# A change to a kernel

A Trainium2 kernel in raw Bass. Each change is traced through the code before it is run; then its result is given, and at the end why.

## The inputs

The reference program's inputs, by name, type and shape:

~~~text
x: float32 [3125, 32]
src: int32 [53125]
dst: int32 [53125]
edge_type_86: int32 [53125]
edge_weight: float32 [53125]
L0_gnn_weight: float32 [16, 32, 32]
L0_gnn_w_comp: float32 [86, 16]
L0_gnn_self_loop_weight: float32 [32, 32]
L0_gnn_A1_w: float32 [32, 32]
L0_gnn_A1_b: float32 [32]
L0_gnn_A2_w: float32 [32, 32]
L0_gnn_A2_b: float32 [32]
L0_gnn_rel_emb: float32 [86, 32]
~~~

## The kernel

This version passes the check below. Parts that the changes do not touch are left out, as marked.

~~~python
from collections import namedtuple
from contextlib import ExitStack
import numpy as np
import concourse.bass as bass
import concourse.mybir as mybir
from concourse.alu_op_type import AluOpType as ALU
F32 = mybir.dt.float32
BF16 = mybir.dt.bfloat16
I32 = mybir.dt.int32
U32 = mybir.dt.uint32
ACT = mybir.ActivationFunctionType
AX = mybir.AxisListType.X
P = 128
D = 32
NB = 16
EPS = 1e-5
SLOTS = 25
PARTS = (8, 7, 10)
WIDE = max(PARTS)
LEFT = PARTS[0] + PARTS[1]
BANKS = (slice(0, LEFT), slice(LEFT, SLOTS))
GC = 4
KT = NB * D // P
BPT = P // D
KEY = 4096
RECIP, SHIFT = 5243, 17
LW = D + 2
MW = WIDE * LW
TERMS = 3
SRCW = P + D
TABW = 3 * D
There = namedtuple("There", "ahead new turn weigh spread count")
def graph_kernel(nc, x, src, dst, etype, weight, bases, w_comp, self_w, a1_w, a1_b, a2_w, a2_b, rel_emb, out):
    N, E, R = x.shape[0], src.shape[0], w_comp.shape[0]
    ROWS = N // SLOTS
    PAD = N
    assert N == ROWS * SLOTS and ROWS < P
    CH = -(-E // (P * GC)) * GC
    GROUPS = CH // GC
    NBLK = 4
    BR = CH // NBLK
    FULL = E // P
    TAIL = E - FULL * P
    LASTROWS = FULL - (NBLK - 1) * BR
    assert CH == BR * NBLK and LASTROWS == BR - 1 and GROUPS % 4 == 0
    NT = -(-SLOTS // 4)
    TAB_CUTS = (0, 3, 5, NT)
    PIECES = len(TAB_CUTS) - 1
    SQ = 5
    QS = SLOTS // SQ
    src_tab = nc.dram_tensor("src_tab", [P * SLOTS, SRCW], F32).ap()
    dst_tab = nc.dram_tensor("dst_tab", [P * SLOTS, D], F32).ap()
    self_tab = nc.dram_tensor("self_tab", [P * SLOTS, D], F32).ap()
    x1_tab = nc.dram_tensor("x1_tab", [P * SLOTS, LW], F32).ap()
    chunk_tab = nc.dram_tensor("chunk_tab", [CH, 2 * P], F32).ap()
    type_tab = nc.dram_tensor("type_tab", [CH, P], BF16).ap()
    ctx = ExitStack()
    with ctx:
        def sb(name, shape, dt=F32):
            return ctx.enter_context(nc.sbuf_tensor(name, shape, dt))
        def sem(name):
            return ctx.enter_context(nc.semaphore(name))
        def need(eng, s, n):
            if not (isinstance(n, int) and n <= 0):
                eng.wait_ge(s, n)
        ident_i = sb("ident_i", [P, P], I32)
        ident = sb("ident", [P, P])
        iota_k = sb("iota_k", [P, 3 * P])
# ... lines 69 to 88 left out
        scratch = sb("scratch", [P, 4, 2 * CH])
# ... lines 90 to 92 left out
        k_all = sb("k_all", [P, 2, CH])
        lo_all = sb("lo_all", [P, 2, CH])
# ... lines 95 to 99 left out
        comp_p = sb("comp_p", [R, 3, NB], BF16)
        base_w = sb("base_w", [P, KT, D])
        w_raw = sb("w_raw", [D, 3, D])
        prod_w = sb("prod_w", [P, 4, TABW])
        bias_t = sb("bias_t", [P, 2, D])
        xT = sb("xT", [P, NT, P])
        dst_rows = sb("dst_rows", [P, SLOTS, D])
        self_rows = sb("self_rows", [P, SLOTS, D])
        stage = [sb(f"stage{i}", [P, 2, 2 * GC], U32) for i in range(2)]
        types_b = [sb(f"types_b{i}", [R, GC * P], BF16) for i in range(2)]
        type_hot = [sb(f"type_hot{i}", [R, GC * P], BF16) for i in range(2)]
        gx = [sb(f"gx{i}", [P, GC, SRCW]) for i in range(2)]
        gy = [sb(f"gy{i}", [P, GC, D]) for i in range(2)]
        compT = [sb(f"compT{i}", [3 * NB, GC * P], BF16) for i in range(2)]
        xsT = [sb(f"xsT{i}", [P, GC * P]) for i in range(2)]
        z_rows = sb("z_rows", [P, SLOTS * 2 * P])
        z = [z_rows[:, i * KT * GC * P:(i + 1) * KT * GC * P].rearrange("p (k e) -> p k e", k=KT) for i in range(2)]
        rows = z_rows[:, :].rearrange("p (s e) -> p s e", s=SLOTS)
        msgT = [sb(f"msgT{i}", [P, P]) for i in range(2)]
        yr = [sb(f"yr{i}", [P, GC, D]) for i in range(2)]
        prod = [sb(f"prod{i}", [P, GC, D]) for i in range(2)]
        score = [sb(f"score{i}", [P, GC]) for i in range(2)]
        score_r = [sb(f"score_r{i}", [P, GC]) for i in range(2)]
        att = [sb(f"att{i}", [P, GC]) for i in range(2)]
        row_hot = [sb(f"row_hot{i}", [P, GC, 3 * P], BF16) for i in range(2)]
        slot_hot = [sb(f"slot_hot{i}", [P, GC, MW], BF16) for i in range(2)]
        spread = [sb(f"spread{i}", [P, GC, TERMS, MW], BF16) for i in range(2)]
        wx = [sb(f"wx{i}", [P, GC, LW]) for i in range(2)]
        wx_rest = [sb(f"wx_rest{i}", [P, GC, LW]) for i in range(2)]
        wx_terms = [sb(f"wx_terms{i}", [P, GC, TERMS, LW], BF16) for i in range(2)]
        counts = sb("counts", [P, (CH + 1) * SLOTS])
        src_rows = counts[:, 0:SLOTS * SRCW].rearrange("p (s c) -> p s c", c=SRCW)
        chunk_no = sb("chunk_no", [P, CH])
        grew = [sb(f"grew{i}", [P, GC, SLOTS]) for i in range(2)]
        grew_at = [sb(f"grew_at{i}", [P, GC, SLOTS]) for i in range(2)]
        last_of = sb("last_of", [P, GC, SLOTS])
        last_f = sb("last_f", [P, SLOTS])
        last_chunk = sb("last_chunk", [P, SLOTS], U32)
        key_f = sb("key_f", [P, SLOTS])
        key_u = sb("key_u", [P, SLOTS], U32)
        last_src = sb("last_src", [P, SLOTS], U32)
        curr = sb("curr", [P, SLOTS, D])
        has_in = sb("has_in", [P, SLOTS])
        h0 = sb("h0", [P, SLOTS, D])
        h1 = sb("h1", [P, SLOTS, D])
        mean = sb("mean", [P, SLOTS])
        cen, sq = dst_rows, self_rows
        var = sb("var", [P, SLOTS])
        std = sb("std", [P, SLOTS])
        rstd = sb("rstd", [P, SLOTS])
        x1 = sb("x1", [P, SLOTS, LW])
        y_out = sb("y_out", [P, SLOTS, D])
        dst_stage = [sb(f"dst_stage{i}", [P, 2 * GC], U32) for i in range(2)]
        g1 = [gx[i][:, :, 0:LW] for i in range(2)]
        acc = ctx.enter_context(nc.psum_tensor("acc", [P, 2, 512], F32))
        sums = [acc[:, 0, 0:PARTS[0] * LW], acc[:, 0, PARTS[0] * LW:LEFT * LW], acc[:, 1, 0:PARTS[2] * LW]]
        rep_ps = ctx.enter_context(nc.psum_tensor("rep_ps", [P, 2, 512], F32))
        comp_ps = ctx.enter_context(nc.psum_tensor("comp_ps", [P, 512], F32))
        xs_ps = ctx.enter_context(nc.psum_tensor("xs_ps", [P, 512], F32))
        msgT_ps = ctx.enter_context(nc.psum_tensor("msgT_ps", [P, P], F32))
        rel_msg_ps = ctx.enter_context(nc.psum_tensor("rel_msg_ps", [P, 4, GC, D], F32))
# ... lines 161 to 215 left out
        term2_ready = sem("term2_ready")
        terms_ready = sem("terms_ready")
        dist_ready = sem("dist_ready")
        hot_ready = sem("hot_ready")
        slot_ready = sem("slot_ready")
        spread_ready = sem("spread_ready")
        scattered = sem("scattered")
        counted = sem("counted")
        grew_ready = sem("grew_ready")
        grew_at_ready = sem("grew_at_ready")
        last_kept = sem("last_kept")
        last_ready = sem("last_ready")
        rows_in = [sem(f"rows_in{i}") for i in range(QS)]
        last_src_ready = sem("last_src_ready")
        curr_in = [sem(f"curr_in{i}") for i in range(QS)]
        acc_read = sem("acc_read")
        var_ready = sem("var_ready")
        std_ready = sem("std_ready")
        x1_ready = sem("x1_ready")
        x1_stored = sem("x1_stored")
        staged1 = sem("staged1")
        gathered1 = [sem(f"gathered1{i}") for i in range(2)]
        slot_ready1 = sem("slot_ready1")
        dist_ready1 = sem("dist_ready1")
        wx_ready = sem("wx_ready")
        term1_ready1 = sem("term1_ready1")
        rest_ready1 = sem("rest_ready1")
        term2_ready1 = sem("term2_ready1")
        wx_terms_ready1 = sem("wx_terms_ready1")
        hot_ready1 = sem("hot_ready1")
        spread_ready1 = sem("spread_ready1")
        scattered1 = sem("scattered1")
        out_ready = sem("out_ready")
        out_stored = sem("out_stored")
        block = ctx.enter_context(nc.Block())
        def pairs(eng, first, last, step):
            with eng.Fori(first // 2, last // 2) as i:
                for b in range(2):
                    step(2 * i + b, b)
        def slots(eng, slot):
            def peeled(ts):
                for t in ts:
                    slot(t, t % 2, t // 2, There(t <= GROUPS - 2, t < GROUPS, 1 <= t <= GROUPS, 2 <= t <= GROUPS + 1,
                                                 3 <= t <= GROUPS + 2, 4 <= t <= GROUPS + 3))
            peeled(range(6))
            with eng.Fori(3, GROUPS // 2 - 1) as i:
                for b in range(2):
                    slot(2 * i + b, b, i, There(True, True, True, True, True, True))
            peeled(range(GROUPS - 2, GROUPS + 4))
        @block.sync
        def _(sp):
            nblk = "(b r) e -> r b e"
            def load_edges(tile, ap, s):
                full = ap[0:(NBLK - 1) * BR * P].rearrange("(b r e) -> r b e", r=BR, e=P)
                sp.dma_start(tile[:, 0:NBLK - 1, :], full).then_inc(s, 16)
                rest = ap[(NBLK - 1) * BR * P:FULL * P].rearrange("(r e) -> r e", e=P)
                sp.dma_start(tile[0:LASTROWS, NBLK - 1, :], rest).then_inc(s, 16)
                sp.dma_start(tile[LASTROWS:BR, NBLK - 1, 0:TAIL],
                             ap[FULL * P:E].rearrange("(r e) -> r e", r=1)).then_inc(s, 16)
            sp.wait_ge(x_padded, 1)
            sp.dma_start(x_sb[0:ROWS, :, :], x.rearrange("(r s) f -> r s f", s=SLOTS)).then_inc(x_loaded, 16)
            for a, w in enumerate((a1_w, a2_w, self_w)):
                sp.dma_start(w_raw[:, a, :], w).then_inc(par_loaded, 16)
            sp.dma_start(bias_t[:, 0, :], a1_b.rearrange("(r f) -> r f", r=1).to_broadcast([P, D])).then_inc(par_loaded, 16)
            sp.dma_start(bias_t[:, 1, :], a2_b.rearrange("(r f) -> r f", r=1).to_broadcast([P, D])).then_inc(par_loaded, 16)
            sp.wait_ge(edges_padded, 4)
            load_edges(src_n, src, idx_loaded)
            load_edges(dst_n, dst, idx_loaded)
            load_edges(typ_n, etype, typ_loaded)
            load_edges(wgt_n, weight, wgt_loaded)
            sp.dma_start(small_raw[:, 0:D], rel_emb).then_inc(small_loaded, 16)
            sp.dma_start(small_raw[:, D:D + NB], w_comp).then_inc(small_loaded, 16)
            sp.dma_start(base_w[:, :, :], bases.rearrange("b i o -> (b i) o").rearrange("(k m) o -> m k o", k=KT)
                         ).then_inc(base_loaded, 16)
            sp.wait_ge(typ_ready, 1)
            sp.dma_start(type_tab.rearrange(nblk, b=NBLK), typ_nb[:, :, :]).then_inc(types_stored, 16)
            sp.wait_ge(x_spread, BPT)
            def store_slots(tab, tile, ss, stored):
                sp.dma_start(tab.rearrange("(r s) f -> r s f", s=SLOTS)[:, ss, :], tile[:, ss, :]).then_inc(stored, 16)
            for first, last in zip(TAB_CUTS[:-1], TAB_CUTS[1:]):
                ss = slice(4 * first, min(4 * last, SLOTS))
                sp.wait_ge(tab_ready, last)
                store_slots(src_tab, src_rows, ss, src_stored)
                store_slots(dst_tab, dst_rows, ss, dst_stored)
            store_slots(self_tab, self_rows, slice(0, SLOTS), self_stored)
            sp.wait_ge(keys_ready, 1)
            sp.dma_start(chunk_tab.rearrange(nblk, b=NBLK), chunk_n[:, :, :]).then_inc(chunk_stored, 16)
            sp.wait_ge(types_stored, 16)
            def load_types(t, b):
                need(sp, type_hot_ready, t - 1)
                sp.dma_start(types_b[b][:, :],
                             type_tab[bass.ds(t * GC, GC), :].rearrange("(a c) e -> a (c e)", a=1).to_broadcast([R, GC * P])
                             ).then_inc(types_loaded[b], 16)
            load_types(0, 0)
            load_types(1, 1)
            pairs(sp, 2, GROUPS, load_types)
            for q in range(QS):
                ss = slice(q * SQ, (q + 1) * SQ)
                sp.wait_ge(x1_ready, q + 1)
                sp.dma_start(x1_tab.rearrange("(r s) f -> r s f", s=SLOTS)[:, ss, :], x1[:, ss, :]).then_inc(x1_stored, 16)
            for n, ss in enumerate(BANKS):
                sp.wait_ge(out_ready, n + 1)
                sp.dma_start(out.rearrange("(r s) f -> r s f", s=SLOTS)[:, ss, :], y_out[0:ROWS, ss, :]
                             ).then_inc(out_stored, 16)
            for s, n in ((types_stored, 1), (chunk_stored, 1), (src_stored, PIECES), (dst_stored, PIECES), (self_stored, 1),
                         (x1_stored, QS), (out_stored, 2)):
                sp.wait_ge(s, 16 * n)
        @block.gpsimd
        def _(pool):
# ... lines 325 to 327 left out
            g.iota(rep_i[:, :, :], [[1, NB], [0, D]], base=0, channel_multiplier=-1).then_inc(pool_const, 1)
            g.iota(iota_k[:, :], [[1, 3 * P]], base=0, channel_multiplier=0, **small).then_inc(pool_const, 1)
            g.iota(iota_lx[:, :, :], [[1, WIDE], [0, LW]], base=0, channel_multiplier=0, **small).then_inc(pool_const, 1)
            g.iota(chunk_no[:, :], [[1, CH]], base=0, channel_multiplier=0, **small).then_inc(pool_const, 1)
            g.iota(type_id[:, :], [[0, 1]], base=0, channel_multiplier=1, **small).then_inc(pool_const, 1)
            g.iota(node_id[:, :], [[1, SLOTS]], base=0, channel_multiplier=SLOTS, **small).then_inc(pool_const, 1)
# ... lines 334 to 340 left out
            g.tensor_tensor(chunk_n[:, :, P:2 * P], src_nf[:, :, :],
                            pos_key[0:BR, :].unsqueeze(1).to_broadcast([BR, NBLK, P]), ALU.add).then_inc(keys_ready, 1)
            pool.wait_ge(src_stored, 16 * PIECES)
            pool.wait_ge(dst_stored, 16 * PIECES)
            pool.wait_ge(idx_copied, 1)
            def in_pairs(stage_pair, gather):
                def pair(p, c, ahead=True):
                    gather(p, c, 0)
                    if ahead:
                        stage_pair(p + 1, 1 - c, p)
                    gather(p, c, 1)
# ... lines 352 to 358 left out
            def stage_pair0(p, c, done):
                for b in range(2):
                    need(pool, gathered[b], done * (32 * GC))
                g.tensor_copy(stage[c][:, :, :], idx_all[:, :, bass.ds(p * 2 * GC, 2 * GC)]).then_inc(staged, 1)
# ... lines 363 to 376 left out
            pool.wait_ge(self_stored, 16)
            pool.wait_ge(last_ready, 1)
            for s in range(SLOTS):
                g.indirect_dma_start(rows[:, s, :], None, chunk_tab,
                                     bass.IndirectOffsetOnAxis(last_chunk[:, s:s + 1], 0)).then_inc(rows_in[s // SQ], 16)
            for s in range(SLOTS):
                if s % SQ == 0:
                    pool.wait_ge(last_src_ready, s // SQ + 1)
                g.indirect_dma_start(curr[:, s, :], None, self_tab,
                                     bass.IndirectOffsetOnAxis(last_src[:, s:s + 1], 0)).then_inc(curr_in[s // SQ], 16)
            pool.wait_ge(x1_stored, 16 * QS)
            def stage_pair1(p, c, done):
                for b in range(2):
                    need(pool, gathered1[b], done * (16 * GC))
                g.tensor_copy(dst_stage[c][:, :], idx_all[:, 1, bass.ds(p * 2 * GC, 2 * GC)]).then_inc(staged1, 1)
            def gather1(p, c, b):
                t = 2 * p + b
                need(pool, wx_ready, t - 1)
                pool.wait_ge(staged1, p + 1)
                pool.sem_inc(turns, 1)
                for j in range(GC):
                    at = slice(b * GC + j, b * GC + j + 1)
                    g.indirect_dma_start(g1[b][:, j, :], None, x1_tab, bass.IndirectOffsetOnAxis(dst_stage[c][:, at], 0)
                                         ).then_inc(gathered1[b], 16)
            in_pairs(stage_pair1, gather1)
        @block.tensor
        def _(pe):
            te = nc.tensor
            def clear_sums():
                for h in range(2):
                    te.matmul(acc[:, h, :], zeros[:, :], zrow[:, :], start=True, stop=True)
# ... lines 408 to 416 left out
            for j in range(NT):
                ns = min(4, SLOTS - 4 * j)
                pe.wait_ge(xT_copied, 1 if j < 4 else 3)
                if j >= 2:
                    pe.wait_ge(tab_ready, j - 1)
                te.matmul(rep_ps[:, j % 2, 0:ns * TABW], xT[0:ns * D, j, :],
                          prod_w[0:ns * D, 0:ns, :].rearrange("p s c -> p (s c)"),
                          start=True, stop=True).then_inc(products_ready, 1)
            pe.wait_ge(nat_ready, 2)
            pe.wait_ge(wgt_loaded, 48)
            for ps, tile in ((acc[:, 0, :], src_nf[:, :, :]), (acc[:, 1, :], chunk_n[:, :, 0:P]),
                             (comp_ps[:, :], wgt_n[:, :, :])):
                for b in range(NBLK):
                    m = te.transpose(ps[:, b * BR:(b + 1) * BR], tile[:, b, :], ident[0:BR, 0:BR])
                m.then_inc(edges_turned, 1)
            pe.wait_ge(idx_copied, 1)
            clear_sums()
            pe.wait_ge(tab_ready, NT)
            pe.wait_ge(w_copied, 1)
            pe.wait_ge(parts_ready, 1)
            pe.wait_ge(base_loaded, 16)
            def look_up_comp(t, b):
                pe.wait_ge(type_hot_ready, t + 1)
                need(pe, comp_copied, t)
                te.matmul(comp_ps[0:3 * NB, :], comp_p[:, :, :].rearrange("r a c -> r (a c)"), type_hot[b][:, :],
                          start=True, stop=True).then_inc(comp_ready, 1)
            def turn_x(t, b, chunks, got):
                if chunks[0] == 0:
                    need(pe, xs_copied, t)
                    pe.wait_ge(gathered[b], got)
                for j in chunks:
                    m = te.transpose(xs_ps[:, j * P:(j + 1) * P], gx[b][:, j, 0:P], ident[:, :])
                if chunks[-1] == GC - 1:
                    m.then_inc(xs_ready, 1)
            def look_up_rel(t, b):
                need(pe, yr_ready, t)
                need(pe, value_ready, t - 2)
                for j in range(GC):
                    for a in range(3):
                        m = te.matmul(rel_ps[:, b, j, :], type_hot[b][:, j * P:(j + 1) * P], rel_p[:, a, :],
                                      start=(a == 0), stop=(a == 2))
                m.then_inc(rel_ready, 1)
            def repeat_comp(t, b, k):
                if k == 0:
                    pe.wait_ge(comp_copied, t + 1)
                need(pe, z_ready, t * KT + k - 1)
                te.matmul(rep_ps[:, k % 2, :], rep[:, k * P:(k + 1) * P], compT[b][:, :],
                          start=True, stop=True).then_inc(rep_ready, 1)
            def add_part(b, j, h):
                cols = PARTS[h] * LW
                for a in range(TERMS):
                    m = te.matmul(sums[h], row_hot[b][:, j, h * P:(h + 1) * P], spread[b][:, j, a, 0:cols],
                                  start=False, stop=True, skip_group_check=True)
                return m
            def scatter(t, b, j, hs):
                if hs[0] == 0:
                    if j % 2 == 0:
                        pe.wait_ge(hot_ready, 2 * t + (j // 2 + 1))
                    pe.wait_ge(spread_ready, t * GC + j + 1)
                    need(pe, counted, t * GC + j)
                for h in hs:
                    m = add_part(b, j, h)
                if hs[-1] == 2:
                    m.then_inc(scattered, 1)
            def messages(t, b, k):
                if k == 0:
                    pe.wait_ge(z_ready, (t + 1) * KT)
                    need(pe, msgT_copied, t)
                for j in range(GC):
                    m = te.matmul(msgT_ps[j * D:(j + 1) * D, :], base_w[:, k, :], z[b][:, k, j * P:(j + 1) * P],
                                  start=(k == 0), stop=(k == KT - 1))
                if k == KT - 1:
                    m.then_inc(msgT_ready, 1)
            def turn_messages(t, b):
                pe.wait_ge(msgT_copied, t + 1)
                te.transpose(msg_ps[:, b, :, :].rearrange("p c f -> p (c f)"), msgT[b][:, :], ident[:, :]
                             ).then_inc(msg_ready, 1)
            def slot(t, b, half, has):
                got = (half + 1 if b == 0 else half + 2) * (32 * GC)
                for j in range(GC):
                    if has.new:
                        repeat_comp(t, b, j)
                    if has.turn:
                        messages(t - 1, 1 - b, j)
                    if has.ahead and j == 1:
                        look_up_comp(t + 1, 1 - b)
                    if has.ahead and j >= 2:
                        turn_x(t + 1, 1 - b, (0, 1) if j == 2 else (2, 3), got)
                    if has.ahead and j == GC - 1:
                        look_up_rel(t + 1, 1 - b)
                    if has.spread:
                        scatter(t - 3, 1 - b, j, (0, 1))
                    if has.turn and j == GC - 1:
                        turn_messages(t - 1, 1 - b)
                    if has.spread:
                        scatter(t - 3, 1 - b, j, (2,))
            look_up_comp(0, 0)
            turn_x(0, 0, range(GC), 32 * GC)
            look_up_rel(0, 0)
            slots(pe, slot)
            pe.wait_ge(acc_read, 1)
            pe.wait_ge(counted, CH)
            clear_sums()
            def scatter1(t, b):
                pe.wait_ge(hot_ready1, t + 1)
                for j in range(GC):
                    pe.wait_ge(spread_ready1, t * GC + (j + 1))
                    for h in range(3):
                        m = add_part(b, j, h)
                    m.then_inc(scattered1, 1)
            pairs(pe, 0, GROUPS, scatter1)
        @block.scalar
        def _(act):
            sc = nc.scalar
            def copy_comp(t, b):
                act.wait_ge(comp_ready, t + 1)
                need(act, rep_ready, (t - 1) * KT)
                sc.activation(compT[b][:, :], comp_ps[0:3 * NB, :], ACT.Copy).then_inc(comp_copied, 1)
            def copy_xs(t, b):
                act.wait_ge(xs_ready, t + 1)
                need(act, z_ready, (t - 1) * KT)
                sc.activation(xsT[b][:, :], xs_ps[:, :], ACT.Copy).then_inc(xs_copied, 1)
            def count(t, j):
                c = t * GC + j
                act.wait_ge(scattered, c + 1)
                for h, ss in enumerate(BANKS):
                    n = ss.stop - ss.start
                    m = sc.activation(counts[:, bass.ds(c * SLOTS + (SLOTS + ss.start), n)].unsqueeze(2),
                                      acc[:, h, 0:n * LW].rearrange("p (l f) -> p l f", f=LW)[:, :, D:D + 1], ACT.Copy)
                m.then_inc(counted, 1)
            def attention(t, b):
                act.wait_ge(score_ready, t + 1)
                sc.activation(score_r[b][:, :], score[b][:, :], ACT.Relu, scale=float(D) ** -0.5).then_inc(relu_ready, 1)
                act.wait_ge(relu_ready, t + 1)
                need(act, value_ready, t - 1)
                sc.activation(att[b][:, :], score_r[b][:, :], ACT.Tanh).then_inc(att_ready, 1)
            def row_dists(t, b, chunks):
                if chunks[0] == 0:
                    need(act, scattered, (t - 1) * GC)
                for j in chunks:
                    m = sc.activation(row_hot[b][:, j, :], iota_k[:, :], ACT.Abs, bias=neg_k[:, 1, bass.ds(t * GC + j, 1)])
                m.then_inc(dist_ready, 1)
            def row_hots(t, b, n):
                act.wait_ge(dist_ready, 2 * t + (n + 1))
                js = slice(2 * n, 2 * n + 2)
                sc.activation(row_hot[b][:, js, :], row_hot[b][:, js, :], ACT.Relu, bias=ones[:, 0:1], scale=-1.0
                              ).then_inc(hot_ready, 1)
            def slot(t, b, half, has):
                if has.spread:
                    count(t - 3, 0)
                if has.weigh:
                    act.wait_ge(value_ready, t - 1)
                    need(act, spread_ready, (t - 3) * GC)
                    sc.activation(wx_terms[b][:, :, 0, 0:D], wx[b][:, :, 0:D], ACT.Copy).then_inc(term1_ready, 1)
                    row_dists(t - 2, b, (0, 1))
                if has.spread:
                    count(t - 3, 1)
                if has.new:
                    attention(t, b)
                if has.ahead:
                    copy_comp(t + 1, 1 - b)
                if has.weigh:
                    act.wait_ge(rest_ready, t - 1)
                    sc.activation(wx_terms[b][:, :, 1, 0:D], wx_rest[b][:, :, 0:D], ACT.Copy).then_inc(term2_ready, 1)
                    row_dists(t - 2, b, (2, 3))
                if has.spread:
                    count(t - 3, 2)
                if has.weigh:
                    row_hots(t - 2, b, 0)
                if has.turn:
                    act.wait_ge(msgT_ready, t)
                    need(act, msg_ready, t - 2)
                    sc.activation(msgT[1 - b][:, :], msgT_ps[:, :], ACT.Copy).then_inc(msgT_copied, 1)
                if has.ahead:
                    copy_xs(t + 1, 1 - b)
                if has.weigh:
                    row_hots(t - 2, b, 1)
                if has.spread:
                    count(t - 3, 3)
            act.wait_ge(x_turned, 4)
            sc.activation(xT[:, 0:4, :], xs_ps[:, :].rearrange("p (j e) -> p j e", j=4), ACT.Copy).then_inc(xT_copied, 1)
            act.wait_ge(x_turned, NT)
            rest = rel_msg_ps[:, :, :, :].rearrange("p a c f -> p (a c f)").rearrange("p (j e) -> p j e", j=4)
            sc.activation(xT[:, 4:NT - 1, :], rest[:, 0:NT - 5, :], ACT.Copy).then_inc(xT_copied, 1)
            sc.activation(xT[0:D, NT - 1, :], rest[0:D, NT - 5, :], ACT.Copy).then_inc(xT_copied, 1)
            for r in range(BPT):
                sc.activation(src_rows[:, :, r * D:(r + 1) * D], x_sb[:, :, :], ACT.Copy).then_inc(x_spread, 1)
            copy_comp(0, 0)
            act.wait_ge(neg_k_ready, 1)
            copy_xs(0, 0)
            slots(act, slot)
            def norm_root(n, ss):
                act.wait_ge(var_ready, n)
                sc.activation(std[:, ss], var[:, ss], ACT.Sqrt, bias=eps_t[:, 0:1], scale=1.0 / D).then_inc(std_ready, 1)
            for q in range(QS):
                norm_root(q + 1, slice(q * SQ, (q + 1) * SQ))
            def slot1(t, b):
                act.wait_ge(wx_ready, t + 1)
                need(act, spread_ready1, (t - 1) * GC)
                sc.activation(wx_terms[b][:, :, 0, :], wx[b][:, :, :], ACT.Copy).then_inc(term1_ready1, 1)
                need(act, scattered1, (t - 1) * GC)
                for j in range(GC):
                    m = sc.activation(row_hot[b][:, j, :], iota_k[:, :], ACT.Abs, bias=neg_k[:, 0, bass.ds(t * GC + j, 1)])
                m.then_inc(dist_ready1, 1)
                act.wait_ge(rest_ready1, t + 1)
                sc.activation(wx_terms[b][:, :, 1, :], wx_rest[b][:, :, :], ACT.Copy).then_inc(term2_ready1, 1)
                act.wait_ge(dist_ready1, t + 1)
                sc.activation(row_hot[b][:, :, :], row_hot[b][:, :, :], ACT.Relu, bias=ones[:, 0:1], scale=-1.0
                              ).then_inc(hot_ready1, 1)
            for t in range(2):
                slot1(t, t)
            pairs(act, 2, GROUPS, slot1)
            norm_root(QS + 1, BANKS[0])
            norm_root(QS + 2, BANKS[1])
        @block.vector
        def _(ve):
            v = nc.vector
            done = [0]
            def link(ins):
                done[0] += 1
                ins.then_inc(dve, 1)
                ve.wait_ge(dve, done[0])
            def slots_b(ap, n=D):
                return ap.unsqueeze(2).to_broadcast([P, ap.shape[1], n])
# ... lines 641 to 645 left out
            ve.wait_ge(pool_const, 1)
            v.tensor_scalar(ident[:, :], ident_i[:, :], 0.0, None, ALU.is_equal).then_inc(dve_const, 1)
            v.memset(zeros[:, :], 0.0)
            v.memset(zrow[:, :], 0.0)
# ... lines 650 to 677 left out
            for a in range(2):
                ve.wait_ge(edges_turned, a + 1)
                m = v.tensor_copy(idx_all[:, a, :], acc[:, a, 0:CH])
            m.then_inc(idx_copied, 1)
            ve.wait_ge(small_loaded, 32)
            link(v.tensor_copy(small_bf[:, 0, :], small_raw[:, :]))
            link(v.tensor_tensor(small_res[:, 0, :], small_raw[:, :], small_bf[:, 0, :], ALU.subtract))
            link(v.tensor_copy(small_bf[:, 1, :], small_res[:, 0, :]))
            link(v.tensor_tensor(small_res[:, 1, :], small_res[:, 0, :], small_bf[:, 1, :], ALU.subtract))
            link(v.tensor_copy(small_bf[:, 2, :], small_res[:, 1, :]))
            v.tensor_copy(rel_p[:, :, :], small_bf[:, :, 0:D])
            v.tensor_copy(comp_p[:, :, :], small_bf[:, :, D:D + NB]).then_inc(parts_ready, 1)
            ve.wait_ge(edges_turned, 3)
            v.tensor_copy(w_all[:, :], comp_ps[:, 0:CH]).then_inc(w_copied, 1)
            v.memset(last_f[:, :], 0.0)
            v.memset(has_in[:, :], 0.0)
            def type_one_hot(t, b, got):
                ve.wait_ge(types_loaded[b], got)
                need(ve, rel_ready, t - 1)
                v.tensor_scalar(type_hot[b][:, :], types_b[b][:, :], type_id[0:R, 0:1], None,
                                ALU.is_equal).then_inc(type_hot_ready, 1)
            type_one_hot(0, 0, 16)
            link(v.tensor_copy(n_f[:, :, :], idx_all[:, :, :]))
            link(v.tensor_scalar(q_i[:, :, :], n_f[:, :, :], float(RECIP), None, ALU.mult))
            link(v.tensor_scalar(q_i[:, :, :], q_i[:, :, :], SHIFT, None, ALU.logical_shift_right))
            link(v.tensor_copy(row_f[:, :, :], q_i[:, :, :]))
            link(v.scalar_tensor_tensor(slot_f[:, :, :], row_f[:, :, :], -float(SLOTS), n_f[:, :, :], ALU.mult, ALU.add))
            link(v.tensor_scalar(n_f[:, :, :], slot_f[:, :, :], float(PARTS[0]), None, ALU.is_ge))
            link(v.scalar_tensor_tensor(part_f[:, :, :], slot_f[:, :, :], float(LEFT), n_f[:, :, :], ALU.is_ge, ALU.add))
            v.scalar_tensor_tensor(k_all[:, :, :], part_f[:, :, :], float(P), row_f[:, :, :], ALU.mult, ALU.add)
            link(v.scalar_tensor_tensor(slot_f[:, :, :], part_f[:, :, :], -float(PARTS[1]), slot_f[:, :, :],
                                        ALU.mult, ALU.add))
            link(v.scalar_tensor_tensor(lo_all[:, :, :], n_f[:, :, :], -float(PARTS[0] - PARTS[1]), slot_f[:, :, :],
                                        ALU.mult, ALU.add))
            v.tensor_scalar(neg_k[:, :, :], k_all[:, :, :], -1.0, None, ALU.mult).then_inc(neg_k_ready, 1)
            def times_x(t, b, k):
                ve.wait_ge(rep_ready, t * KT + (k + 1))
                if k == 0:
                    ve.wait_ge(xs_copied, t + 1)
                    need(ve, msgT_ready, t - 1)
                v.tensor_tensor(z[b][:, k, :], rep_ps[:, k % 2, :], xsT[b][:, :], ALU.mult).then_inc(z_ready, 1)
            def weigh(t, b):
                ve.wait_ge(msg_ready, t + 1)
                ve.wait_ge(att_ready, t + 1)
                need(ve, term1_ready, t - 1)
                v.tensor_tensor(wx[b][:, :, 0:D], msg_ps[:, b, :, :],
                                att[b][:, :].unsqueeze(2).to_broadcast([P, GC, D]), ALU.mult).then_inc(value_ready, 1)
            def take_rest(t, b):
                ve.wait_ge(term1_ready, t + 1)
                need(ve, term2_ready, t - 1)
                v.tensor_tensor(wx_rest[b][:, :, 0:D], wx[b][:, :, 0:D], wx_terms[b][:, :, 0, 0:D], ALU.subtract
                                ).then_inc(rest_ready, 1)
            def take_last_term(t, b):
                ve.wait_ge(term2_ready, t + 1)
                v.tensor_tensor(wx_terms[b][:, :, 2, 0:D], wx_rest[b][:, :, 0:D], wx_terms[b][:, :, 1, 0:D], ALU.subtract
                                ).then_inc(terms_ready, 1)
            def slot_one_hots(t, b, a, chunks, ready):
                for j in chunks:
                    m = v.tensor_scalar(slot_hot[b][:, j, :], iota_lx[:, :, :].rearrange("p l f -> p (l f)"),
                                        lo_all[:, a, bass.ds(t * GC + j, 1)], None, ALU.is_equal)
                m.then_inc(ready, 1)
            def spread_chunk(b, j, ready):
                v.tensor_tensor(spread[b][:, j, :, :].rearrange("p a (l f) -> p a l f", f=LW),
                                slot_hot[b][:, j, :].rearrange("p (l f) -> p l f", f=LW).unsqueeze(1)
                                .to_broadcast([P, TERMS, WIDE, LW]),
                                wx_terms[b][:, j, :, :].unsqueeze(2).to_broadcast([P, TERMS, WIDE, LW]),
                                ALU.mult).then_inc(ready, 1)
            def spread_msg(t, b, j):
                if j == 0:
                    ve.wait_ge(terms_ready, t + 1)
                    ve.wait_ge(slot_ready, 2 * t + 2)
                    need(ve, scattered, (t - 1) * GC)
                spread_chunk(b, j, spread_ready)
            def find_growth(t, b):
                ve.wait_ge(counted, (t + 1) * GC)
                after = counts[:, bass.ds(t * GC * SLOTS + SLOTS, GC * SLOTS)].rearrange("p (c s) -> p c s", s=SLOTS)
                prior = counts[:, bass.ds(t * GC * SLOTS, GC * SLOTS)].rearrange("p (c s) -> p c s", s=SLOTS)
                v.tensor_tensor(grew[b][:, :, :], after, prior, ALU.is_gt).then_inc(grew_ready, 1)
            def number_growth(t, b):
                ve.wait_ge(grew_ready, t + 1)
                v.tensor_tensor(grew_at[b][:, :, :], grew[b][:, :, :],
                                chunk_no[:, bass.ds(t * GC, GC)].unsqueeze(2).to_broadcast([P, GC, SLOTS]), ALU.mult
                                ).then_inc(grew_at_ready, 1)
            def keep_last(t, b):
                ve.wait_ge(grew_at_ready, t + 1)
                need(ve, last_kept, t)
                v.tensor_tensor(last_of[:, :, :], last_of[:, :, :], grew_at[b][:, :, :], ALU.max).then_inc(last_kept, 1)
            def slot(t, b, half, has):
                if has.spread:
                    spread_msg(t - 3, 1 - b, 0)
                if has.weigh:
                    weigh(t - 2, b)
                if has.new:
                    times_x(t, b, 0)
                    ve.wait_ge(rel_ready, t + 1)
                    ve.wait_ge(gathered[b], (half + 1) * (32 * GC))
                    v.tensor_tensor(yr[b][:, :, :], rel_ps[:, b, :, :], gy[b][:, :, :], ALU.add).then_inc(yr_ready, 1)
                if has.count:
                    find_growth(t - 4, b)
                if has.ahead:
                    type_one_hot(t + 1, 1 - b, (half + 1 if b == 1 else half) * 16 + 16)
                if has.spread:
                    spread_msg(t - 3, 1 - b, 1)
                if has.new:
                    ve.wait_ge(yr_ready, t + 1)
                    v.tensor_tensor(prod[b][:, :, :], yr[b][:, :, :], gx[b][:, :, P:SRCW], ALU.mult
                                    ).then_inc(prod_ready, 1)
                    times_x(t, b, 1)
                    ve.wait_ge(prod_ready, t + 1)
                    need(ve, relu_ready, t - 1)
                    v.tensor_reduce(score[b][:, :], prod[b][:, :, :], AX, ALU.add).then_inc(score_ready, 1)
                if has.weigh:
                    take_rest(t - 2, b)
                if has.count:
                    number_growth(t - 4, b)
                if has.weigh:
                    slot_one_hots(t - 2, b, 1, (0, 1), slot_ready)
                if has.spread:
                    spread_msg(t - 3, 1 - b, 2)
                if has.new:
                    times_x(t, b, 2)
                if has.count:
                    keep_last(t - 4, b)
                if has.weigh:
                    slot_one_hots(t - 2, b, 1, (2, 3), slot_ready)
                if has.spread:
                    spread_msg(t - 3, 1 - b, 3)
                if has.weigh:
                    take_last_term(t - 2, b)
                if has.new:
                    times_x(t, b, 3)
            ve.wait_ge(src_stored, 16 * PIECES)
            v.memset(counts[:, 0:SLOTS], 0.0)
            v.memset(last_of[:, :, :], 0.0)
            slots(ve, slot)
            ve.wait_ge(last_kept, GROUPS)
            link(v.tensor_reduce(last_f[:, :], last_of[:, :, :].rearrange("p c s -> p s c"), AX, ALU.max))
            v.tensor_copy(last_chunk[:, :], last_f[:, :]).then_inc(last_ready, 1)
            ve.wait_ge(scattered, CH)
            v.tensor_scalar(has_in[:, :], counts[:, CH * SLOTS:(CH + 1) * SLOTS], 0.0, None, ALU.is_gt)
            for h, ss in enumerate(BANKS):
                m = v.tensor_copy(h0[:, ss, :], acc[:, h, 0:(ss.stop - ss.start) * LW]
                                  .rearrange("p (l f) -> p l f", f=LW)[:, :, 0:D])
            link(m)
            v.memset(score[0][:, :], 0.0).then_inc(acc_read, 1)
            for q in range(QS):
                ss = slice(q * SQ, (q + 1) * SQ)
                ve.wait_ge(rows_in[q], 16 * SQ)
                for s in range(q * SQ, (q + 1) * SQ):
                    m = v.scalar_tensor_tensor(keyed[:, s, :], rows[:, s, 0:P], node_id[:, s:s + 1], rows[:, s, P:2 * P],
                                               ALU.is_equal, ALU.mult)
                link(m)
                link(v.tensor_reduce(key_f[:, ss], keyed[:, ss, :], AX, ALU.max))
                link(v.tensor_copy(key_u[:, ss], key_f[:, ss]))
                v.tensor_scalar(last_src[:, ss], key_u[:, ss], KEY - 1, None, ALU.bitwise_and).then_inc(last_src_ready, 1)
            def layer_norm(h, o, ss, n):
                link(v.tensor_reduce(mean[:, ss], h[:, ss, :], AX, ALU.add))
                link(v.tensor_scalar(mean[:, ss], mean[:, ss], 1.0 / D, None, ALU.mult))
                link(v.tensor_tensor(cen[:, ss, :], h[:, ss, :], slots_b(mean[:, ss]), ALU.subtract))
                link(v.tensor_tensor(sq[:, ss, :], cen[:, ss, :], cen[:, ss, :], ALU.mult))
                v.tensor_reduce(var[:, ss], sq[:, ss, :], AX, ALU.add).then_inc(var_ready, 1)
                ve.wait_ge(std_ready, n)
                link(v.reciprocal(rstd[:, ss], std[:, ss]))
                link(v.tensor_tensor(o[:, ss, 0:D], cen[:, ss, :], slots_b(rstd[:, ss]), ALU.mult))
            for q in range(QS):
                ss = slice(q * SQ, (q + 1) * SQ)
                ve.wait_ge(curr_in[q], 16 * SQ)
                link(v.tensor_tensor(h1[:, ss, :], h0[:, ss, :], curr[:, ss, :], ALU.add))
                link(v.scalar_tensor_tensor(h0[:, ss, :], h1[:, ss, :], 0.0, slots_b(has_in[:, ss]), ALU.max, ALU.mult))
                link(v.tensor_tensor(h1[:, ss, :], h0[:, ss, :], x_sb[:, ss, :], ALU.add))
                layer_norm(h1, x1, ss, q + 1)
                v.memset(score[0][:, :], 0.0).then_inc(x1_ready, 1)
            def spread_wx(t, b, j):
                if j == 0:
                    ve.wait_ge(wx_terms_ready1, t + 1)
                    ve.wait_ge(slot_ready1, 2 * t + 2)
                    need(ve, scattered1, (t - 1) * GC)
                spread_chunk(b, j, spread_ready1)
            def slot1(t, b, half, new=True, old=True):
                if new:
                    ve.wait_ge(gathered1[b], (half + 1) * (16 * GC))
# ... lines 859 to 867 left out
                if new:
                    ve.wait_ge(term1_ready1, t + 1)
                    v.tensor_tensor(wx_rest[b][:, :, :], wx[b][:, :, :], wx_terms[b][:, :, 0, :], ALU.subtract
                                    ).then_inc(rest_ready1, 1)
                if old:
                    spread_wx(t - 1, 1 - b, 2)
# ... lines 874 to 877 left out
                if new:
                    ve.wait_ge(term2_ready1, t + 1)
                    v.tensor_tensor(wx_terms[b][:, :, 2, :], wx_rest[b][:, :, :], wx_terms[b][:, :, 1, :], ALU.subtract
                                    ).then_inc(wx_terms_ready1, 1)
# ... lines 882 to 887 left out
            slot1(GROUPS, 0, GROUPS // 2, new=False)
            ve.wait_ge(scattered1, CH)
            for h, ss in enumerate(BANKS):
                n = ss.stop - ss.start
# ... lines 892 to 896 left out
            for n, ss in enumerate(BANKS):
                layer_norm(h0, y_out, ss, QS + n + 1)
                v.memset(score[0][:, :], 0.0).then_inc(out_ready, 1)
_INS = ["x", "src", "dst", "edge_type_86", "edge_weight", "L0_gnn_weight", "L0_gnn_w_comp", "L0_gnn_self_loop_weight",
        "L0_gnn_A1_w", "L0_gnn_A1_b", "L0_gnn_A2_w", "L0_gnn_A2_b", "L0_gnn_rel_emb"]
def kernel(**inputs):
# ... lines 903 to 908 left out
    for name in _INS:
        a = _np.ascontiguousarray(inputs[name])
        arrays[f"in_{name}_dram"] = a
        args.append(nc.dram_tensor(f"in_{name}_dram", a.shape, _mybir.dt.from_np(a.dtype), kind="ExternalInput").ap())
    shape = tuple(inputs["x"].shape)
    out = nc.dram_tensor("out_0_dram", shape, _mybir.dt.float32, kind="ExternalOutput").ap()
# ... lines 915 to 918 left out
~~~

## The check

Each version is built for the chip and then run in the instruction-level simulator with its race detector on. The run must end, and the outputs must be finite and agree with the reference within bounds. A version can fail by a data race, a semaphore race, a deadlock, NaN or inf, wrong values, a read of memory that it has not written, or a refusal by the build. The simulator fills memory that was never written with NaN and refuses most reads of bytes that still belong to an earlier tile. The race detector takes semaphore waits and drains, with what follows from them, as order. Queue order serves between TensorE's matmuls and transposes, except in the row-tile case below; on another engine it does not order a compute instruction's write after an earlier compute instruction's read, whatever the distance. It also counts as data races, when nothing orders them, two engines on one PSUM bank and 32-partition quadrant, reads included; two matmuls from different row tiles of one tiling mode into one bank and quadrant; and two Pool instructions in which different Q7 cores both read or both write the same 16 partitions, the cores being counted from each operand's start partition. A wait on an engine's compute instruction covers its earlier compute instructions. Most reads of SBUF or PSUM bytes last written under another tensor's name are refused, padding included.

## Change 1, to the kernel above

~~~diff
--- before.py
+++ after.py
@@ -48,6 +48,10 @@
     PIECES = len(TAB_CUTS) - 1
     SQ = 5
     QS = SLOTS // SQ
+    TG = 5
+    TC = TG * GC
+    TB = 4
+    assert TC % TB == 0 and TC * WIDE <= MW and TC * SLOTS <= 512 and TB // 2 * (TC // TB) * 3 * P <= GC * TERMS * MW
     src_tab = nc.dram_tensor("src_tab", [P * SLOTS, SRCW], F32).ap()
     dst_tab = nc.dram_tensor("dst_tab", [P * SLOTS, D], F32).ap()
     self_tab = nc.dram_tensor("self_tab", [P * SLOTS, D], F32).ap()
@@ -112,9 +116,7 @@
         gy = [sb(f"gy{i}", [P, GC, D]) for i in range(2)]
         compT = [sb(f"compT{i}", [3 * NB, GC * P], BF16) for i in range(2)]
         xsT = [sb(f"xsT{i}", [P, GC * P]) for i in range(2)]
-        z_rows = sb("z_rows", [P, SLOTS * 2 * P])
-        z = [z_rows[:, i * KT * GC * P:(i + 1) * KT * GC * P].rearrange("p (k e) -> p k e", k=KT) for i in range(2)]
-        rows = z_rows[:, :].rearrange("p (s e) -> p s e", s=SLOTS)
+        z = [sb(f"z{i}", [P, KT, GC * P]) for i in range(2)]
         msgT = [sb(f"msgT{i}", [P, P]) for i in range(2)]
         yr = [sb(f"yr{i}", [P, GC, D]) for i in range(2)]
         prod = [sb(f"prod{i}", [P, GC, D]) for i in range(2)]
@@ -128,11 +130,19 @@
         wx_rest = [sb(f"wx_rest{i}", [P, GC, LW]) for i in range(2)]
         wx_terms = [sb(f"wx_terms{i}", [P, GC, TERMS, LW], BF16) for i in range(2)]
         counts = sb("counts", [P, (CH + 1) * SLOTS])
+        rows = counts[:, 0:SLOTS * 2 * P].rearrange("p (s e) -> p s e", s=SLOTS)
+        assert SLOTS * 2 * P <= (CH - TC) * SLOTS
         src_rows = counts[:, 0:SLOTS * SRCW].rearrange("p (s c) -> p s c", c=SRCW)
         chunk_no = sb("chunk_no", [P, CH])
         grew = [sb(f"grew{i}", [P, GC, SLOTS]) for i in range(2)]
         grew_at = [sb(f"grew_at{i}", [P, GC, SLOTS]) for i in range(2)]
         last_of = sb("last_of", [P, GC, SLOTS])
+        tail_last = sb("tail_last", [P, SLOTS])
+        tail_hot = [spread[q // 2][:, :, :, :].rearrange("p c a m -> p (c a m)")
+                    [:, (q % 2) * (TC // TB) * 3 * P:(q % 2 + 1) * (TC // TB) * 3 * P]
+                    .rearrange("p (c k) -> p c k", k=3 * P) for q in range(TB)]
+        tail_slot_hot = slot_hot[0][:, 0, 0:TC * WIDE].rearrange("p (c l) -> p c l", l=WIDE)
+        tail_grew, tail_at = (scratch[:, i, 0:TC * SLOTS].rearrange("p (c s) -> p c s", s=SLOTS) for i in range(2))
         last_f = sb("last_f", [P, SLOTS])
         last_chunk = sb("last_chunk", [P, SLOTS], U32)
         key_f = sb("key_f", [P, SLOTS])
@@ -225,6 +235,9 @@
         grew_at_ready = sem("grew_at_ready")
         last_kept = sem("last_kept")
         last_ready = sem("last_ready")
+        tail_hot_ready = sem("tail_hot_ready")
+        tail_counted = sem("tail_counted")
+        tail_read = sem("tail_read")
         rows_in = [sem(f"rows_in{i}") for i in range(QS)]
         last_src_ready = sem("last_src_ready")
         curr_in = [sem(f"curr_in{i}") for i in range(QS)]
@@ -252,16 +265,18 @@
             with eng.Fori(first // 2, last // 2) as i:
                 for b in range(2):
                     step(2 * i + b, b)
-        def slots(eng, slot):
+        def slots(eng, slot, after={}):
             def peeled(ts):
                 for t in ts:
                     slot(t, t % 2, t // 2, There(t <= GROUPS - 2, t < GROUPS, 1 <= t <= GROUPS, 2 <= t <= GROUPS + 1,
-                                                 3 <= t <= GROUPS + 2, 4 <= t <= GROUPS + 3))
+                                                 3 <= t <= GROUPS + 2, 4 <= t < GROUPS + 4 - TG))
+                    if t in after:
+                        after[t]()
             peeled(range(6))
             with eng.Fori(3, GROUPS // 2 - 1) as i:
                 for b in range(2):
                     slot(2 * i + b, b, i, There(True, True, True, True, True, True))
-            peeled(range(GROUPS - 2, GROUPS + 4))
+            peeled(range(GROUPS - 2, GROUPS + 3))
         @block.sync
         def _(sp):
             nblk = "(b r) e -> r b e"
@@ -430,7 +445,6 @@
                     m = te.transpose(ps[:, b * BR:(b + 1) * BR], tile[:, b, :], ident[0:BR, 0:BR])
                 m.then_inc(edges_turned, 1)
             pe.wait_ge(idx_copied, 1)
-            clear_sums()
             pe.wait_ge(tab_ready, NT)
             pe.wait_ge(w_copied, 1)
             pe.wait_ge(parts_ready, 1)
@@ -513,7 +527,19 @@
             look_up_comp(0, 0)
             turn_x(0, 0, range(GC), 32 * GC)
             look_up_rel(0, 0)
-            slots(pe, slot)
+            def count_tail():
+                pe.wait_ge(tail_hot_ready, TB + 1)
+                for c in range(TC):
+                    hot = tail_hot[c // (TC // TB)][:, c % (TC // TB), :]
+                    for h, n in enumerate(PARTS):
+                        at = c * SLOTS + sum(PARTS[:h])
+                        m = te.matmul(acc[:, 0, at:at + n], hot[:, h * P:(h + 1) * P], tail_slot_hot[:, c, 0:n],
+                                      start=True, stop=True)
+                m.then_inc(tail_counted, 1)
+            def start_sums():
+                pe.wait_ge(tail_read, 1)
+                clear_sums()
+            slots(pe, slot, {1: count_tail, 2: start_sums})
             pe.wait_ge(acc_read, 1)
             pe.wait_ge(counted, CH)
             clear_sums()
@@ -616,10 +642,11 @@
                 sc.activation(wx_terms[b][:, :, 0, :], wx[b][:, :, :], ACT.Copy).then_inc(term1_ready1, 1)
                 need(act, scattered1, (t - 1) * GC)
                 for j in range(GC):
+                    if j == GC - 1:
+                        act.wait_ge(rest_ready1, t + 1)
+                        sc.activation(wx_terms[b][:, :, 1, :], wx_rest[b][:, :, :], ACT.Copy).then_inc(term2_ready1, 1)
                     m = sc.activation(row_hot[b][:, j, :], iota_k[:, :], ACT.Abs, bias=neg_k[:, 0, bass.ds(t * GC + j, 1)])
                 m.then_inc(dist_ready1, 1)
-                act.wait_ge(rest_ready1, t + 1)
-                sc.activation(wx_terms[b][:, :, 1, :], wx_rest[b][:, :, :], ACT.Copy).then_inc(term2_ready1, 1)
                 act.wait_ge(dist_ready1, t + 1)
                 sc.activation(row_hot[b][:, :, :], row_hot[b][:, :, :], ACT.Relu, bias=ones[:, 0:1], scale=-1.0
                               ).then_inc(hot_ready1, 1)
@@ -689,8 +716,6 @@
             v.tensor_copy(comp_p[:, :, :], small_bf[:, :, D:D + NB]).then_inc(parts_ready, 1)
             ve.wait_ge(edges_turned, 3)
             v.tensor_copy(w_all[:, :], comp_ps[:, 0:CH]).then_inc(w_copied, 1)
-            v.memset(last_f[:, :], 0.0)
-            v.memset(has_in[:, :], 0.0)
             def type_one_hot(t, b, got):
                 ve.wait_ge(types_loaded[b], got)
                 need(ve, rel_ready, t - 1)
@@ -809,18 +834,25 @@
             ve.wait_ge(src_stored, 16 * PIECES)
             v.memset(counts[:, 0:SLOTS], 0.0)
             v.memset(last_of[:, :, :], 0.0)
-            slots(ve, slot)
-            ve.wait_ge(last_kept, GROUPS)
-            link(v.tensor_reduce(last_f[:, :], last_of[:, :, :].rearrange("p c s -> p s c"), AX, ALU.max))
-            v.tensor_copy(last_chunk[:, :], last_f[:, :]).then_inc(last_ready, 1)
-            ve.wait_ge(scattered, CH)
-            v.tensor_scalar(has_in[:, :], counts[:, CH * SLOTS:(CH + 1) * SLOTS], 0.0, None, ALU.is_gt)
-            for h, ss in enumerate(BANKS):
-                m = v.tensor_copy(h0[:, ss, :], acc[:, h, 0:(ss.stop - ss.start) * LW]
-                                  .rearrange("p (l f) -> p l f", f=LW)[:, :, 0:D])
-            link(m)
-            v.memset(score[0][:, :], 0.0).then_inc(acc_read, 1)
-            for q in range(QS):
+            def tail_one_hots(qs):
+                n = TC // TB
+                for q in qs:
+                    v.tensor_tensor(tail_hot[q], iota_k[:, :].unsqueeze(1).to_broadcast([P, n, 3 * P]),
+                                    k_all[:, 1, CH - TC + q * n:CH - TC + (q + 1) * n].unsqueeze(2)
+                                    .to_broadcast([P, n, 3 * P]), ALU.is_equal).then_inc(tail_hot_ready, 1)
+            def find_tail_last():
+                ve.wait_ge(tail_counted, 1)
+                link(v.tensor_scalar(tail_grew, acc[:, 0, 0:TC * SLOTS].rearrange("p (c s) -> p c s", s=SLOTS), 0.0, None,
+                                     ALU.is_gt))
+                link(v.tensor_tensor(tail_at, tail_grew, chunk_no[:, CH - TC:CH].unsqueeze(2).to_broadcast([P, TC, SLOTS]),
+                                     ALU.mult))
+                v.tensor_reduce(tail_last[:, :], tail_at.rearrange("p c s -> p s c"), AX, ALU.max).then_inc(tail_read, 1)
+            def find_last_chunk():
+                ve.wait_ge(last_kept, GROUPS - TG)
+                link(v.tensor_reduce(last_f[:, :], last_of[:, :, :].rearrange("p c s -> p s c"), AX, ALU.max))
+                link(v.tensor_tensor(last_f[:, :], last_f[:, :], tail_last[:, :], ALU.max))
+                v.tensor_copy(last_chunk[:, :], last_f[:, :]).then_inc(last_ready, 1)
+            def find_last_src(q):
                 ss = slice(q * SQ, (q + 1) * SQ)
                 ve.wait_ge(rows_in[q], 16 * SQ)
                 for s in range(q * SQ, (q + 1) * SQ):
@@ -830,6 +862,24 @@
                 link(v.tensor_reduce(key_f[:, ss], keyed[:, ss, :], AX, ALU.max))
                 link(v.tensor_copy(key_u[:, ss], key_f[:, ss]))
                 v.tensor_scalar(last_src[:, ss], key_u[:, ss], KEY - 1, None, ALU.bitwise_and).then_inc(last_src_ready, 1)
+            v.tensor_tensor(tail_slot_hot, iota_k[:, 0:WIDE].unsqueeze(1).to_broadcast([P, TC, WIDE]),
+                            lo_all[:, 1, CH - TC:CH].unsqueeze(2).to_broadcast([P, TC, WIDE]), ALU.is_equal
+                            ).then_inc(tail_hot_ready, 1)
+            tail_one_hots((0, 1))
+            def two_pieces():
+                find_last_src(2)
+                find_last_src(3)
+            slots(ve, slot, {0: lambda: tail_one_hots((2, 3)), 1: find_tail_last, GROUPS - 2: find_last_chunk,
+                             GROUPS - 1: lambda: find_last_src(0), GROUPS: lambda: find_last_src(1),
+                             GROUPS + 1: two_pieces, GROUPS + 2: lambda: find_last_src(4)})
+            ve.wait_ge(scattered, CH)
+            ve.wait_ge(counted, CH)
+            v.tensor_scalar(has_in[:, :], counts[:, CH * SLOTS:(CH + 1) * SLOTS], 0.0, None, ALU.is_gt)
+            for h, ss in enumerate(BANKS):
+                m = v.tensor_copy(h0[:, ss, :], acc[:, h, 0:(ss.stop - ss.start) * LW]
+                                  .rearrange("p (l f) -> p l f", f=LW)[:, :, 0:D])
+            link(m)
+            v.memset(score[0][:, :], 0.0).then_inc(acc_read, 1)
             def layer_norm(h, o, ss, n):
                 link(v.tensor_reduce(mean[:, ss], h[:, ss, :], AX, ALU.add))
                 link(v.tensor_scalar(mean[:, ss], mean[:, ss], 1.0 / D, None, ALU.mult))
~~~

### Trace

1. Hunks in order.
- Constants TG=5, TC=20, TB=4 and an assert.
- `z_rows` gives way to two tensors `z{i}`.
- `rows` becomes a view of `counts`. `tail_last` is new; `tail_hot` views `spread`, `tail_slot_hot` views `slot_hot[0]`, and `tail_grew`/`tail_at` view `scratch`.
- Three semaphores: `tail_hot_ready`, `tail_counted`, `tail_read`.
- `slots` takes callbacks, shortens `has.count` and drops slot GROUPS+3.
- PE: the early `clear_sums` goes; `count_tail` (acc bank 0) comes after slot 1 and `start_sums` after slot 2.
- ScalarE `slot1`: the term-2 copy moves before the last row distance.
- VectorE: memsets of `last_f` and `has_in` go; tail functions are added, `find_last_src` runs inside the slots, and a wait on `counted` is added.

2. Sizes. KT = 4, LW = 34, MW = 340. TC*WIDE = 200 ≤ 340. TC*SLOTS = 500 ≤ 512. A quarter of `tail_hot` is 5*384 = 1920, two make 3840 ≤ 4*3*340 = 4080. `SLOTS*2*P` = 6400 ≤ (CH-20)*25 needs CH ≥ 276; GROUPS%4==0 makes CH a multiple of 16, so CH ≥ 288, and `scratch[:, i, :]` has 2*CH ≥ 576 ≥ 500 columns. With E = 53125 the printed formula gives CH = 416, which meets both bounds. SBUF: `z_rows` held 25600 bytes per partition, the two `z` hold 16384, and `tail_last` adds 100. Space shrinks.

3. Which groups are counted where? `4 <= t < GROUPS + 4 - TG` gives t ≤ GROUPS-2, hence groups 0..GROUPS-6, chunks 0..CH-21. The Fori runs t = 6..GROUPS-3, where count is True, in agreement. The tail takes CH-20..CH-1. `find_last_chunk` waits `last_kept, GROUPS - TG`, met by `keep_last(GROUPS-6)` in slot GROUPS-2. Nothing is missed or doubled. Slot GROUPS+3 had only count work, since spread ends at GROUPS+2, so dropping it loses nothing.

4. Is the tail arithmetic the same? `tail_hot[c//5][:, c%5, :]` is the one-hot of `k_all[:, 1, ...]` over 0..383; part h takes 128 columns as stationary operand. Moving operand: `tail_slot_hot[:, c, 0:n]`, the one-hot of `lo_all`. Output columns start at c*25 + 0, 8, 15. Local indices: slot 8 gives part 1, 8-7-1 = 0; slot 15 gives part 2, 15-14-1 = 0. So column order is slot order. A positive per-chunk count is what cumulative growth meant, and multiplying by `chunk_no[:, CH-TC:CH]` and taking the max, then the max with `last_f`, gives the last chunk. Padding edges (node N) land on row ROWS, as in the scatter; its `last_chunk` stays at most CH-1, in bounds.

5. Are the one-hots' inputs ready? `lo_all` is linked; `k_all` precedes linked instructions, so a later wait covers it. `iota_k` comes before `type_id` in Pool's queue; `type_one_hot` already reads `type_id` before this point, and a wait for that covers `iota_k`. That wait sits in left-out lines. The operands are bf16 SBUF outputs from fp32 SBUF inputs starting at partition 0, and the matmul takes bf16 on both sides.

6. Deadlock around slots 0 to 2? `tail_hot_ready` receives 1 + 2 before the slots and 2 after VectorE slot 0: 5 = TB+1. PE slot 1 needs `type_hot_ready` 3 and `yr_ready` 2 from VectorE slot 1, which needs PE's `rep_ready` up to 8, produced by `repeat_comp(1, ·)` in PE slot 1. Neither needs a callback first. PE then runs `count_tail`; VectorE after its slot 1 waits `tail_counted`, then increments `tail_read`; PE after slot 2 waits it. VectorE slot 2 starts after `find_tail_last`, and PE slot 2 does not wait on `tail_read`. No cycle.

7. acc hazards. Before `count_tail`, VectorE's copies out of acc are closed by PE's `wait_ge(idx_copied, 1)`. Every tail matmul has start=True: the Trainium skill's PSUM page says first_mm clears bits, not data, over the bank, so earlier columns keep their values, and no group stays open. All 500 columns read are written. VectorE reads after `tail_counted`; `clear_sums` comes after `tail_read`, whose increment is on a reduce issued after the linked read of acc. ScalarE's first `count` needs `scattered` 1, which PE raises in slot 3 after clearing. The zero matmul sets the bits of both banks before `start=False` sums. No bank conflict remains.

8. Reuse of `spread`, `slot_hot[0]`, `scratch`. VectorE rewrites `slot_hot[0]` in slot 2 and `spread[0]` in slot 3, both after it waited `tail_counted`, which sits on the last matmul; the TensorE page says matmuls complete in program order. `tail_grew` overwrites scratch after linked use of the index arithmetic. Where `keyed` lives is left out. It cannot be in `z_rows`, which the old `rows` filled entirely; should it be in scratch, the tail reads there are covered by later links.

9. `rows` in `counts`: could the gathers overwrite counts still in use? They write columns 0..6399, below (CH-20)*25. Pool waits `last_ready`, after `find_growth(GROUPS-6)`, which waited `counted` ≥ CH-20. ScalarE's later counts start at column (CH-19-1+1)*25; exactly, chunk CH-20 writes at (CH-20)*25+25, above the gathers. Chunk CH-21's write is covered by that wait. The growth reads end before `last_kept`, on which VectorE waited. `has_in` reads at CH*25, untouched. The old `src_rows` stores were waited via `src_stored`. Same tensor name throughout.

10. Callbacks at the end. `find_last_src(0)` after slot GROUPS-1 waits `rows_in[0]` 80 = 5 DMAs of 16. Pool reaches them after the last x gathers, which VectorE slot GROUPS-1 itself consumed, so Pool is not held by later slots. Pieces 0,1,(2,3),4 cover QS = 5, and `last_src_ready` rises 1..5 in order. `tail_last` is read in `find_last_chunk` after links covering its write. No link occurs inside the Fori.

11. Removed memsets: `last_f` and `has_in` are written in full before any read. Before `h0` is copied from acc, `ve.wait_ge(counted, CH)` closes ScalarE's reads and the write that `has_in` reads. `link(m)` covers `has_in`.

12. ScalarE `slot1`: `rest_ready1` t+1 needs `term1_ready1` t+1, issued before the loop. Could VectorE reach it only after `dist_ready1` or `hot_ready1` of t? The printed `spread_wx` for t-1 needs scatters of older groups, whose `hot_ready1` came from earlier slots. Part of VectorE `slot1` is left out. `wx_terms` reuse is guarded by `need(act, spread_ready1, (t - 1) * GC)`; `dist_ready1` stays on the last distance.

13. No fault stands. The riskiest access is the gather into `rows` over `counts`, closed by `pool.wait_ge(last_ready, 1)` after VectorE's wait on `counted`. What remains is the unseen placement of `keyed` and the left-out part of `slot1`. The forecast is a pass.

Verdict before the run: it passes the check (chance of passing: 84 in 100).

### Result

The version passed the check.

## Why change 1 passed

A near version read memory that it had not written, or went out of bounds:

~~~text
RuntimeError: Attempt to read data for sbuf tensor counts (id: 86) accessed memory that's uninitialized
~~~

From that version to this one:

~~~diff
--- before.py
+++ after.py
@@ -643,8 +643,9 @@
                 need(act, scattered1, (t - 1) * GC)
                 for j in range(GC):
+                    if j == GC - 1:
+                        act.wait_ge(rest_ready1, t + 1)
+                        sc.activation(wx_terms[b][:, :, 1, :], wx_rest[b][:, :, :], ACT.Copy).then_inc(term2_ready1, 1)
                     m = sc.activation(row_hot[b][:, j, :], iota_k[:, :], ACT.Abs, bias=neg_k[:, 0, bass.ds(t * GC + j, 1)])
                 m.then_inc(dist_ready1, 1)
-                act.wait_ge(rest_ready1, t + 1)
-                sc.activation(wx_terms[b][:, :, 1, :], wx_rest[b][:, :, :], ACT.Copy).then_inc(term2_ready1, 1)
                 act.wait_ge(dist_ready1, t + 1)
                 sc.activation(row_hot[b][:, :, :], row_hot[b][:, :, :], ACT.Relu, bias=ones[:, 0:1], scale=-1.0
@@ -873,4 +874,5 @@
                              GROUPS + 1: two_pieces, GROUPS + 2: lambda: find_last_src(4)})
             ve.wait_ge(scattered, CH)
+            ve.wait_ge(counted, CH)
             v.tensor_scalar(has_in[:, :], counts[:, CH * SLOTS:(CH + 1) * SLOTS], 0.0, None, ALU.is_gt)
             for h, ss in enumerate(BANKS):
~~~

The fragile place is the read of the last column block, `counts[:, CH * SLOTS:(CH + 1) * SLOTS]`. ScalarE writes that block in `count` for the last chunk, after `scattered` reaches CH.

In the kernel before the change, VectorE had `ve.wait_ge(last_kept, GROUPS)`. That came after `find_growth(GROUPS-1)`, which had waited for `counted` to reach CH.

Change 1 stops growth at group GROUPS-6, so VectorE's last growth wait covers only `counted` ≥ CH-20. `ve.wait_ge(scattered, CH)` shows that TensorE finished, not that ScalarE has copied the counts out.

The near version lacks `ve.wait_ge(counted, CH)`, and its message names `counts` as uninitialized. Of the differing lines only that wait orders this read, so the tie is firm, though the message gives no column. The move inside ScalarE's `slot1` touches no `counts` bytes.

The same wait should also keep VectorE's copies of `acc` into `h0` apart from ScalarE's reads of those banks, which the PSUM page counts as a collision. That pair was not run separately.

The deciding rule comes from the check: between engines, semaphore waits and drains, with what follows from them, order a read after a write, and a read of memory not yet written fails. Here nothing but a wait on `counted` at CH gives that order for the last block.

On a chip. No chip run of this version is shown, and a pass in the simulator leaves that open.

The trace in hindsight. The forecast was right. Step 11 decided it: it ties `ve.wait_ge(counted, CH)` to both ScalarE's reads of `acc` and the block that `has_in` reads. Step 3 supplies the count behind it: growth ends at group GROUPS-6, hence chunk CH-21. Step 13 ranks the gather into `rows` as the riskiest access, while the near version broke at the step 11 wait.

Steps 5, 8 and 12 rest partly on left-out lines: the wait before `type_id`, the home of `keyed`, and the rest of VectorE `slot1`. The pass settles these doubts for the simulator only.

To carry over. When a change shortens or removes a loop whose waits also ordered a later read, find that read's producer and check that a wait on the producer's own semaphore still reaches the last value, here `counted` at CH rather than `scattered` at CH.
